# A change to a kernel

A Trainium2 kernel in raw Bass. Each change is traced through the code before it is run; then its result is given, and at the end why.

## The inputs

From the reference program:

~~~python
kernel_name = 'mk_seq_preln_d1_jaxref_r8_727b3c'
_drawn_inputs = setup_inputs
def setup_inputs(seed: int=0):
    np.random.seed(seed)
    _w = jnp.asarray
    def _L0_attn_setup():
        import jax, jax.numpy as jnp
        import numpy as np
        EMBED_DIM = 128
        NUM_HEADS = 16
        HEAD_DIM = EMBED_DIM // NUM_HEADS
        FEATURE_EPS = 1e-06
        DEN_EPS = 1e-06
        key = jax.random.key(seed)
        k_x, k_qw, k_qb, k_ow, k_ob = jax.random.split(key, 5)
        b, l = (2, 256)
        x = jax.random.normal(k_x, (b, l, EMBED_DIM), dtype=jnp.float32)
        s = 1.0 / np.sqrt(EMBED_DIM)
        qkv_w = jax.random.uniform(k_qw, (3 * EMBED_DIM, EMBED_DIM), minval=-s, maxval=s, dtype=jnp.float32)
        qkv_b = jax.random.uniform(k_qb, (3 * EMBED_DIM,), minval=-s, maxval=s, dtype=jnp.float32)
        out_w = jax.random.uniform(k_ow, (EMBED_DIM, EMBED_DIM), minval=-s, maxval=s, dtype=jnp.float32)
        out_b = jax.random.uniform(k_ob, (EMBED_DIM,), minval=-s, maxval=s, dtype=jnp.float32)
        return {'x': x, 'qkv_w': qkv_w, 'qkv_b': qkv_b, 'out_w': out_w, 'out_b': out_b}
    _L0_attn_in = _L0_attn_setup()
    def _L0_ffn_setup():
        import jax, jax.numpy as jnp
        import numpy as np
        B, S, D, E, K = (4, 256, 128, 8, 2)
        H = 4 * D
        key = jax.random.key(seed)
        k0, k1, k2, k3 = jax.random.split(key, 4)
        x = jax.random.normal(k0, (B, S, D), dtype=jnp.float32)
        router_w = jax.random.normal(k1, (E, D), dtype=jnp.float32) * 0.02
        w1 = jax.random.normal(k2, (E, H, D), dtype=jnp.float32) * 0.02
        w2 = jax.random.normal(k3, (E, D, H), dtype=jnp.float32) * 0.02
        return {'x': x, 'router_w': router_w, 'w1': w1, 'w2': w2}
    _L0_ffn_in = _L0_ffn_setup()
    _d = {'L0_attn_x': _L0_attn_in['x'], 'L0_attn_qkv_w': _L0_attn_in['qkv_w'], 'L0_attn_qkv_b': _L0_attn_in['qkv_b'], 'L0_attn_out_w': _L0_attn_in['out_w'], 'L0_attn_out_b': _L0_attn_in['out_b'], 'L0_ffn_router_w': _L0_ffn_in['router_w'], 'L0_ffn_w1': _L0_ffn_in['w1'], 'L0_ffn_w2': _L0_ffn_in['w2']}
    _x0 = _d['L0_attn_x']
    _d['L0_attn_x'] = jax.random.normal(jax.random.fold_in(jax.random.key(seed), 1), (4, 512, 128), dtype=_x0.dtype)
    del _x0
    return _d
def setup_inputs(seed=0):
    import zlib
    import numpy as np
    out = dict(_drawn_inputs(seed))
    spreads = {}
    factors = {'L0_ffn_router_w': 5.241, 'L0_ffn_w1': 4.622, 'L0_ffn_w2': 4.574}
    for name, (base, spread) in spreads.items():
        noise = np.random.default_rng([zlib.crc32(name.encode()), seed]).standard_normal(out[name].shape)
        drawn = base * np.exp(spread * noise) if base else spread * noise
        out[name] = jnp.asarray(drawn.astype(out[name].dtype))
    for name, factor in factors.items():
        out[name] = (out[name] * factor).astype(out[name].dtype)
    return out
~~~

## The kernel

This version passes the check below. Parts that the changes do not touch are left out, as marked.

~~~python
from contextlib import ExitStack
import numpy as np
import concourse.bass as bass
from concourse import mybir
P = 128
F32 = mybir.dt.float32
F32R = mybir.dt.float32r
BF16 = mybir.dt.bfloat16
I32 = mybir.dt.int32
ALU = mybir.AluOpType
ACT = mybir.ActivationFunctionType
AX = mybir.AxisListType
B, L, D = 4, 512, 128
HEADS, HD = 16, 8
E, H, TOPK = 8, 512, 2
T = B * L
TB = L // P
NT = T // P
HC = H // P
STEPS = 1 + HD
CAP = T + P
TILES = (TOPK * T - E) // P + E
FULL_AFTER = [-(-(TOPK * L * b - E * (P - 1)) // P) for b in (B - 2, B - 1)]
PART_ENDS = (*FULL_AFTER, TILES)
PARTS = len(PART_ENDS)
ROW = D + 2
NOWHERE = float(1 << 20)
LN_EPS, FEATURE_EPS, DEN_EPS = 1e-5, 1e-6, 1e-6
KVS, CUMS, PRODS = 4, 3, 3
W1S = 3
WARM_UP = 14
RING = 6
def constants():
    i = np.arange(P)
    tok = (np.arange(NT)[None, :, None] * P + i[:, None, None] + T * np.arange(TOPK)[None, None, :])
    head = i // HD
    head32 = (head[:, None] == np.arange(32)[None, :])
    cols = [
# ... lines 39 to 41 left out
        np.tile(np.eye(HD).reshape(1, -1), (P, 1)),
        tok.reshape(P, -1),
        np.tile(float(E) - np.arange(E), (P, 1)),
        np.tile(float(CAP) * np.arange(E), (P, 1)),
        np.tile(np.arange(TILES), (P, 1)),
    ]
    return np.ascontiguousarray(np.concatenate([c.astype(np.float32) for c in cols], axis=1))
CONST_WIDTHS = dict(ident=P, earlier=P, head=32, eye=HD * HD, dest=NT * TOPK, falling=E, first=E, number=TILES)
def block_kernel(nc, x, qkv_wT, qkv_bT, out_wT, out_b, router_wT, w1T, w2T, const, out):
    with ExitStack() as ctx:
        def sb(name, shape, dt=F32):
            return ctx.enter_context(nc.sbuf_tensor(name, shape, dt))
        def sem(name):
            return ctx.enter_context(nc.semaphore(name))
        ps = ctx.enter_context(nc.psum_tensor("ps", [P, 8, 512], F32))
        XV_B, Q_B, REP_B, NUM_B, DEN_B, BACK_B = 0, 1, 3, 5, 6, 7
        REPS = 2
        qT = [ps[:, Q_B], ps[:, Q_B + 1]]
        ROWS_B, HID_B, RES_BS = 0, REP_B, (Q_B + 1, NUM_B)
        cst = sb("cst", [P, sum(CONST_WIDTHS.values())])
        at, cs = 0, {}
        for name, width in CONST_WIDTHS.items():
            cs[name] = cst[:, at:at + width]
            at += width
        x_tok = sb("x_tok", [P, NT, D])
        x2 = sb("x2", [P, NT, D])
        rows = sb("rows", [P, NT, TOPK, ROW])
        w_qkv = sb("w_qkv", [P, 3 * D])
# ... lines 70 to 78 left out
        earlier = sb("earlier", [P, P], BF16)
# ... lines 80 to 83 left out
        shift = sb("shift", [P, 2, TB])
# ... lines 85 to 113 left out
        first_row = sb("first_row", [P, E], BF16)
        mine = sb("mine", [P, TB, TOPK, E])
        slots = sb("slots", [P, NT, TOPK], I32)
        count = sb("count", [P, E])
        count_up = sb("count_up", [P, E], I32)
        taken = sb("taken", [P, E])
        room = sb("room", [P, E])
        took = sb("took", [P, E])
        tiles_i = sb("tiles_i", [P, E], I32)
        tiles_e = sb("tiles_e", [P, E])
        tiles_end = sb("tiles_end", [P, E])
        tiles_at = sb("tiles_at", [P, E])
        pad_row = sb("pad_row", [P, E], I32)
        ahead = sb("ahead", [P, E, TILES])
        begun = sb("begun", [P, E, TILES])
        start_e = sb("start_e", [P, E, TILES])
        own = sb("own", [P, E, TILES])
        behind = sb("behind", [P, E, TILES])
        begun_n = sb("begun_n", [P, TILES])
        tile_row = sb("tile_row", [P, TILES], I32)
        tile_w = sb("tile_w", [P, TILES], I32)
        padding = sb("padding", [P, ROW])
        xs = [sb(f"xs{i}", [P, ROW]) for i in range(RING)]
        dest = [sb(f"dest{i}", [P, 1], I32) for i in range(RING)]
# ... lines 138 to 141 left out
        yk = sb("yk", [P, TOPK, NT, D])
        sorted_rows = nc.dram_tensor("sorted_rows", (E * CAP, ROW), F32, kind="Internal").ap()
        results = nc.dram_tensor("results", (TOPK * T, D), F32, kind="Internal").ap()
        results_v = results.rearrange("(k b t p) d -> b p k t d", k=TOPK, b=B, p=P)
        x_v = x.rearrange("b (t p) d -> b p t d", p=P)
        out_v = out.rearrange("b (t p) d -> b p t d", p=P)
        s_x = [sem(f"s_xload{b}") for b in range(B)]
        s_wa, s_cst, s_w1, s_w2 = sem("s_wa"), sem("s_cst"), sem("s_w1"), sem("s_w2")
        s_set_dve, s_set_pool = sem("s_set_dve"), sem("s_set_pool")
# ... lines 151 to 161 left out
        s_cnt, s_tab, s_pad = sem("s_cnt"), sem("s_tab"), sem("s_pad")
        s_xs = [sem(f"s_xs{i}") for i in range(RING)]
        s_ys = [sem(f"s_ys{i}") for i in range(RING)]
        s_rowsp, s_rowsT, s_w1e = sem("s_rowsp"), sem("s_rowsT"), sem("s_w1e")
        s_hidp, s_hid, s_resp, s_res, s_dest = sem("s_hidp"), sem("s_hid"), sem("s_resp"), sem("s_res"), sem("s_dest")
        s_back = [[sem(f"s_back{b}_{k}") for k in range(TOPK)] for b in range(B)]
        s_fin, s_out = sem("s_fin"), sem("s_out")
        LN_STEPS = 4
        ROUTE, TAB, RANKS_AT = 18, 20, 256
        TAB_ROWS = TAB - 3
        PEELED = RING * -(-(FULL_AFTER[-1] + 1) // RING)
        assert FULL_AFTER[-1] < PEELED and TILES - PEELED >= 3 and RING % 2 == 0
        POOL_KVS = (1, 2, 4, 6, 8)
        def kvs_before(b, s, pool):
            return b * (len(POOL_KVS) if pool else HD - len(POOL_KVS)) + sum((t in POOL_KVS) == pool for t in range(1, s + 1))
        def later(b, s, n):
            b, s = divmod(STEPS * b + s + n, STEPS)
            return (b, s) if b < B else None
        def pool_makes(step):
            return step is not None and step[1] in POOL_KVS
        def dve_makes(step):
            return step is not None and step[1] > 0 and step[1] not in POOL_KVS
        def counts(part):
            return ps[:, BACK_B if part == 0 else DEN_B, 0:E]
        def pad(engine, e):
            engine.wait_ge(s_tab, TAB * (PARTS - 1) + 2)
            row = engine.value_load(pad_row[0:1, e:e + 1], min_val=e * CAP, max_val=e * CAP + T)
            engine.dma_start(sorted_rows[bass.ds(row, P), :], padding[:]).then_inc(s_pad, 16)
        def table_ready(engine, j):
            for part, begin in enumerate((0, *PART_ENDS[:-1])):
                if isinstance(j, int) and j == begin:
                    engine.wait_ge(s_tab, TAB * part + TAB_ROWS)
        def scans_before(g):
            return STEPS * (g // HD) + g % HD + 2
        block = ctx.enter_context(nc.Block())
        @block.sync
        def _(sp):
            sp.dma_start(x_tok[:, 0:TB, :], x_v[0]).then_inc(s_x[0], 16)
            sp.dma_start(cst[:], const).then_inc(s_cst, 16)
            for dst, src in ((w_qkv, qkv_wT), (b_qkv, qkv_bT), (w_out, out_wT), (b_out, out_b), (w_rt, router_wT)):
                sp.dma_start(dst[:], src).then_inc(s_wa, 16)
            for b in range(1, B):
                sp.dma_start(x_tok[:, TB * b:TB * b + TB, :], x_v[b]).then_inc(s_x[b], 16)
            sp.dma_start(w1[:], w1T).then_inc(s_w1, 16)
            sp.dma_start(w2[:], w2T).then_inc(s_w2, 16)
            def load(j, t, m):
                table_ready(sp, j)
                if isinstance(j, int) and j == 0:
                    for b in range(B - 2):
                        sp.wait_ge(s_sort[b], 16 * TB * TOPK)
                elif isinstance(j, int) and j == PART_ENDS[0]:
                    sp.wait_ge(s_sort[B - 2], 16 * TB * TOPK)
                elif isinstance(j, int) and j == PART_ENDS[1]:
                    sp.wait_ge(s_sort[B - 1], 16 * TB * TOPK)
                    sp.wait_ge(s_pad, 16 * E)
                if not isinstance(m, int) or m > 0:
                    sp.wait_ge(s_res, j - RING + 1)
                    sp.wait_ge(s_dest, j - RING + 1)
                row = sp.value_load(tile_row[0:1, bass.ds(j, 1)], min_val=0, max_val=E * CAP - P)
                sp.dma_start(xs[t][:], sorted_rows[bass.ds(row, P), :]).then_inc(s_xs[t], 16)
            for j in range(PEELED):
                if j in (PART_ENDS[1] - 3, PART_ENDS[1] - 2):
                    for e in range(2):
                        pad(sp, 2 * (j - PART_ENDS[1] + 3) + e)
                load(j, j % RING, j // RING)
            with sp.Fori(PEELED // RING, TILES // RING) as m:
                for t in range(RING):
                    load(m * RING + t, t, m)
            for j in range(TILES // RING * RING, TILES):
                load(j, j % RING, j // RING)
            for t in range(RING):
                sp.wait_ge(s_ys[t], 16 * len(range(t, TILES, RING)))
            for b in range(B):
                sp.dma_start(yk[:, 0, TB * b:TB * b + TB, :], results_v[b][:, 0]).then_inc(s_back[b][0], 16)
                sp.dma_start(yk[:, 1, TB * b:TB * b + TB, :], results_v[b][:, 1]).then_inc(s_back[b][1], 16)
            for b in range(B):
                sp.wait_ge(s_fin, TOPK * (b + 1))
                sp.dma_start(out_v[b], x2[:, TB * b:TB * b + TB, :]).then_inc(s_out, 16)
            sp.wait_ge(s_out, 16 * B)
        @block.gpsimd
        def _(pool):
            def layernorm_scale(n, k, s_mv, s_rs):
                pool.wait_ge(s_mv, TB * (k + 1))
                pool.tensor_scalar(veps[:, n], mv[:, n, :, 1], LN_EPS, None, ALU.add).then_inc(s_rs, 1)
                pool.wait_ge(s_rs, LN_STEPS * k + 1)
                pool.tensor_tensor(rstd[:, n], veps[:, n], power[:], ALU.pow).then_inc(s_rs, 1)
                pool.wait_ge(s_rs, LN_STEPS * k + 2)
                pool.tensor_tensor(shift[:, n], mv[:, n, :, 0], rstd[:, n], ALU.mult).then_inc(s_rs, 1)
                pool.wait_ge(s_rs, LN_STEPS * k + 3)
                pool.tensor_scalar(shift[:, n], shift[:, n], -1.0, None, ALU.mult).then_inc(s_rs, 1)
            def front(b):
                if b > 0:
                    pool.wait_ge(s_xn1, TB * b)
                layernorm_scale(0, b, s_mv1, s_rs1)
            def residual_bias(b):
                if b == 0:
                    pool.wait_ge(s_wa, 16 * 5)
                pool.wait_ge(s_x[b], 16)
                pool.tensor_tensor(x2[:, TB * b:TB * b + TB, :], x_tok[:, TB * b:TB * b + TB, :],
                                   b_out[:].unsqueeze(1).to_broadcast([P, TB, D]), ALU.add).then_inc(s_xb, 1)
            def key_value(b, s):
                g = HD * b + s - 1
# ... lines 264 to 269 left out
            def back(b):
                if b > 0:
                    pool.wait_ge(s_xn2, TB * b)
                layernorm_scale(1, b, s_mv2, s_rs2)
# ... lines 274 to 344 left out
            def front_xT(b):
                act.wait_ge(s_xTp, b + 1)
                if b > 0:
                    act.wait_ge(s_qp, b)
                act.copy(xnT[:], ps[:, XV_B]).then_inc(s_xT, 1)
# ... lines 350 to 358 left out
            def keys_eps(b):
                act.wait_ge(s_set_pool, 6)
                act.wait_ge(s_k, b + 1)
                act.activation(kT[:, b % 2], kT[:, b % 2], ACT.Identity, bias=feature_eps[:, 0:1]).then_inc(s_keps, 1)
            def front_q(b):
                act.wait_ge(s_qp, b + 1)
                act.activation(qT[b % 2], qT[b % 2], ACT.Relu, bias=b_qkv[:, 0:1]).then_inc(s_q, 1)
            def replicated(b, s):
                g = HD * b + s - 1
                act.wait_ge(s_repp, g + 1)
                here = kvs_before(b, s, True)
                if here > 2:
                    act.wait_ge(s_kv_p, here - 2)
                act.copy(vrep[:, here % 2], ps[:, REP_B + g % REPS]).then_inc(s_rep, 1)
            def rden_out(b):
                act.wait_ge(s_rdp, b + 1)
                if b > 0:
                    act.wait_ge(s_att, b)
                act.copy(rden_rep[:], ps[:, DEN_B]).then_inc(s_rdr, 1)
            def back_x2(b):
                act.wait_ge(s_yp, b + 1)
                act.copy(x2[:, TB * b:TB * b + TB, :], ps[:, BACK_B].rearrange("p (t d) -> p t d", d=D)).then_inc(s_x2, 1)
            def back_norm(b):
                act.wait_ge(s_rs2, LN_STEPS * (b + 1))
                for t in range(TB):
                    src = x2[:, TB * b + t].unsqueeze(1).to_broadcast([P, TOPK, D])
                    act.activation(rows[:, TB * b + t, :, 0:D], src, ACT.Identity, bias=shift[:, 1, t:t + 1],
                                   scale=rstd[:, 1, t:t + 1]).then_inc(s_xn2, 1)
            def back_x2T(b):
                act.wait_ge(s_x2Tp, b + 1)
                if b > 0:
                    act.wait_ge(s_lgp, b)
                act.copy(xn2T[:], ps[:, BACK_B]).then_inc(s_x2T, 1)
            def back_logits(b):
                act.wait_ge(s_lgp, b + 1)
                if b > 0:
                    act.wait_ge(s_rt, ROUTE * (b - 1) + 13)
                act.copy(logit, ps[:, BACK_B, 0:TB * E].rearrange("p (t e) -> p t e", e=E)).then_inc(s_lg, 1)
            def back_exp(b):
                act.wait_ge(s_rt, ROUTE * b + 13)
                act.activation(expd[:], below[:], ACT.Exp).then_inc(s_exp, 1)
            def rows_out(j, t):
                act.wait_ge(s_rowsp, j + 1)
                if not isinstance(j, int) or j >= 2:
                    act.wait_ge(s_hidp, j - 1)
                act.copy(xsT[t % 2][:], ps[:, ROWS_B + t % 2, 0:P]).then_inc(s_rowsT, 1)
# ... lines 405 to 439 left out
            def hidden(j, t):
                act.wait_ge(s_hidp, j + 1)
                if not isinstance(j, int) or j >= 2:
                    act.wait_ge(s_resp, j - 1)
                act.activation(hid[t % 2][:], ps[:, HID_B + t % 2], ACT.Gelu).then_inc(s_hid, 1)
# ... lines 445 to 466 left out
        def _(pe):
# ... lines 468 to 484 left out
            def front_q(b):
                if b >= 2:
                    pe.wait_ge(s_prod, STEPS * (b - 1))
                pe.matmul(qT[b % 2], w_qkv[:, 0:D], xnT[:], start=True, stop=True).then_inc(s_qp, 1)
# ... lines 489 to 538 left out
            def back_out(b):
                pe.wait_ge(s_att, b + 1)
                for t in range(TB):
                    mm = pe.matmul(ps[:, BACK_B, D * t:D * t + D], attT[:, P * t:P * t + P], w_out[:],
                                   start=False, stop=True, skip_group_check=True)
                mm.then_inc(s_yp, 1)
            def back_transpose(b):
                pe.wait_ge(s_x2, b + 1)
                pe.wait_ge(s_xn2, TB * (b + 1))
                for t in range(TB):
                    mm = pe.transpose(ps[:, BACK_B, P * t:P * t + P], rows[:, TB * b + t, 0, 0:D], cs["ident"])
                mm.then_inc(s_x2Tp, 1)
            def back_logits(b):
                pe.wait_ge(s_x2T, b + 1)
                for t in range(TB):
                    mm = pe.matmul(ps[:, BACK_B, E * t:E * t + E], xn2T[:, P * t:P * t + P], w_rt[:],
                                   start=True, stop=True)
                mm.then_inc(s_lgp, 1)
            def back_rank(b):
                pe.wait_ge(s_set_pool, 4)
                pe.wait_ge(s_set_dve, 6)
                pe.wait_ge(s_lg, b + 1)
                pe.wait_ge(s_rt, ROUTE * b + 12)
                at = ps[:, BACK_B, RANKS_AT:RANKS_AT + TB * E].rearrange("p (t e) -> p t e", e=E)
                pe.matmul(at, ones[0:1, :], first_row[0:1, :].unsqueeze(1).to_broadcast([1, TB, E]), start=True,
# ... lines 564 to 574 left out
            def count_rows(part):
                batches = B - 2 + part
                if part == 0:
                    pe.wait_ge(s_rt, ROUTE * (B - 3) + 14)
                elif part == 1:
                    pe.wait_ge(s_rdr, B)
                else:
                    pe.wait_ge(s_tab, TAB * (part - 1) + 1)
                pe.wait_ge(s_rt, ROUTE * (batches - 1) + 12)
                for t in range(TB * batches):
                    mm = pe.matmul(counts(part), ones[:], chosen[:, t], start=(t == 0), stop=(t == TB * batches - 1))
                mm.then_inc(s_cnt, 1)
            def rows_in(j, t, m):
                pe.wait_ge(s_xs[t], 16 * (m + 1))
                if not isinstance(j, int) or j >= 2:
                    pe.wait_ge(s_rowsT, j - 1)
                pe.transpose(ps[:, ROWS_B + t % 2, 0:P], xs[t][:, 0:D], cs["ident"]).then_inc(s_rowsp, 1)
            def up(j, t):
                pe.wait_ge(s_rowsT, j + 1)
                pe.wait_ge(s_w1e, j + 1)
                if isinstance(j, int) and j < 2:
                    pe.wait_ge(s_kv_d, kvs_before(B - 1, HD, False))
                    pe.wait_ge(s_rep, kvs_before(B - 1, HD, True))
                if not isinstance(j, int) or j >= 2:
                    pe.wait_ge(s_hid, j - 1)
                for c in range(HC):
                    mm = pe.matmul(ps[:, HID_B + t % 2, P * c:P * c + P], w1e[t % W1S][:, P * c:P * c + P],
                                   xsT[t % 2][:], start=True, stop=True)
                mm.then_inc(s_hidp, 1)
# ... lines 604 to 679 left out
        def _(dve):
            def statistics(src, n, k, s_st, s_mv):
                for t in range(TB):
                    dve.bn_stats(st[:, n, t], src[:, TB * k + t]).then_inc(s_st, 1)
                for t in range(TB):
                    dve.wait_ge(s_st, TB * k + t + 1)
                    dve.bn_aggr(mv[:, n, t], st[:, n, t]).then_inc(s_mv, 1)
            def front_statistics(b):
                dve.wait_ge(s_x[b], 16)
                if b > 0:
                    dve.wait_ge(s_rs1, LN_STEPS * b)
                statistics(x_tok, 0, b, s_st1, s_mv1)
            def normalise(dst, src, n, t):
                return dve.tensor_scalar(dst, src, mv[:, n, t, 0:1], rstd[:, n, t:t + 1], ALU.subtract, ALU.mult)
            def front_norm(b):
                dve.wait_ge(s_rs1, LN_STEPS * b + 2)
                for t in range(TB):
                    normalise(xn[:, t], x_tok[:, TB * b + t], 0, t).then_inc(s_xn1, 1)
            def back_norm(b):
                dve.wait_ge(s_rs2, LN_STEPS * b + 2)
                for t in range(TB):
                    src = x2[:, TB * b + t].unsqueeze(1).to_broadcast([P, TOPK, D])
                    normalise(rows[:, TB * b + t, :, 0:D], src, 1, t).then_inc(s_xn2, 1)
            def front_vlo(b):
                dve.wait_ge(s_vh, b + 1)
                if b >= 2:
                    dve.wait_ge(s_repp, HD * (b - 1))
                dve.scalar_tensor_tensor(out=v_lo[:, b % 2], in0=ps[:, XV_B], scalar=b_qkv[:, 2:3], in1=v_hi[:, b % 2],
                                         op0=ALU.add, op1=ALU.subtract).then_inc(s_vl, 1)
            def keys_eps(b):
                dve.wait_ge(s_k, b + 1)
                dve.tensor_scalar(kT[:, b % 2], kT[:, b % 2], FEATURE_EPS, None, ALU.add).then_inc(s_keps, 1)
            def key_value(b, s):
                g = HD * b + s - 1
                dve.wait_ge(s_keps, b + 1)
                dve.wait_ge(s_repp, g + 1)
                if g >= KVS:
                    dve.wait_ge(s_cum, scans_before(g - KVS))
                dve.tensor_tensor(kv[:, g % KVS], kT[:, b % 2], ps[:, REP_B + g % REPS], ALU.mult).then_inc(s_kv_d, 1)
# ... lines 719 to 744 left out
            def den_max(b):
                dve.wait_ge(s_sum, STEPS * b + 1)
                dve.tensor_scalar(den[:], ps[:, DEN_B, 0:P], DEN_EPS, None, ALU.max).then_inc(s_den, 1)
            def den_reciprocal(b):
                dve.wait_ge(s_den, b + 1)
                if b > 0:
                    dve.wait_ge(s_rdp, b)
                dve.reciprocal(rden[:], den[:]).then_inc(s_rden, 1)
            def back_divide(b):
                dve.wait_ge(s_sum, STEPS * (b + 1))
                dve.wait_ge(s_rdr, b + 1)
                if b > 0:
                    dve.wait_ge(s_yp, b)
                dve.tensor_tensor(attT[:], ps[:, NUM_B], rden_rep[:], ALU.mult).then_inc(s_att, 1)
            def back_statistics(b):
                dve.wait_ge(s_x2, b + 1)
                if b > 0:
                    dve.wait_ge(s_rs2, LN_STEPS * b)
                statistics(x2, 1, b, s_st2, s_mv2)
            def spread_e(ap, n):
                return ap.unsqueeze(2).to_broadcast([P, TB, n])
# ... lines 766 to 776 left out
            def route(b, first, last):
                for n in range(first, last):
                    if n > 0 or b > 0:
                        dve.wait_ge(s_rt, ROUTE * b + n)
                    if n == 0:
                        dve.wait_ge(s_lg, b + 1)
                    if n < 5:
                        ins = pick(n, 0, logit)
                    elif n == 5:
                        ins = dve.scalar_tensor_tensor(out=logit2[:], in0=sel[:, :, 0], scalar=-3e38, in1=logit,
                                                       op0=ALU.mult, op1=ALU.add)
                    elif n < 11:
                        ins = pick(n - 6, 1, logit2[:])
                    elif n == 11:
                        ins = dve.tensor_tensor(chosen[:, TB * b:TB * b + TB], sel[:, :, 0], sel[:, :, 1], ALU.add)
                    elif n == 12:
                        if b > 0:
                            dve.wait_ge(s_exp, b)
                        ins = dve.tensor_tensor(below[:], score_all[:], spread_e(tops[:, :, 0], E + TOPK), ALU.subtract)
                    elif n == 13:
                        dve.wait_ge(s_rank, b + 1)
                        ranks = ps[:, BACK_B, RANKS_AT:RANKS_AT + TB * E].rearrange("p (t e) -> p t e", e=E)
                        ins = dve.tensor_tensor(mine[:], ranks.unsqueeze(2).to_broadcast([P, TB, TOPK, E]), sel[:],
                                                ALU.mult)
                    elif n == 14:
                        ins = dve.tensor_reduce(slots[:, TB * b:TB * b + TB], mine[:], AX.X, ALU.max)
                    elif n == 15:
                        dve.wait_ge(s_exp, b + 1)
                        ins = dve.tensor_reduce(total[:], expd[:, :, 0:E], AX.X, ALU.add)
                    elif n == 16:
                        ins = dve.reciprocal(rtotal[:], total[:])
                    else:
                        ins = dve.tensor_tensor(rows[:, TB * b:TB * b + TB, :, D], expd[:, :, E:],
                                                spread_e(rtotal[:], TOPK), ALU.mult)
                    ins.then_inc(s_rt, 1)
            def table_step(part, n):
                begin, end = (0, *PART_ENDS)[part:part + 2]
                tiles = end - begin
                def by_tile(ap):
                    return ap.unsqueeze(2).to_broadcast([P, E, tiles])
                def to_front(ap):
                    return ap[:, :, 0:tiles].rearrange("p e i -> p i e")
                if n == 0:
                    dve.wait_ge(s_cnt, part + 1)
                    return dve.tensor_copy(count[:], counts(part))
                if n == 1:
                    return dve.tensor_tensor(pad_row[:], count[:], cs["first"], ALU.add)
                if n == 2:
                    return dve.tensor_scalar(count_up[:], count[:], float(P - 1) if part == PARTS - 1 else 0.0, None,
                                             ALU.add)
                if n == 3:
                    return dve.tensor_single_scalar(tiles_i[:], count_up[:], 7, ALU.logical_shift_right)
                if n == 4:
                    return dve.tensor_copy(tiles_e[:], tiles_i[:])
                if n == 5:
                    return dve.tensor_tensor(tiles_e[:], tiles_e[:], taken[:], ALU.subtract)
                if n == 6:
                    return dve.tensor_tensor_scan(tiles_end[:], tiles_e[:], tiles_e[:], 0.0, ALU.add, ALU.bypass)
                if n == 7:
                    return dve.tensor_tensor(tiles_at[:], tiles_end[:], tiles_e[:], ALU.subtract)
                if n == 8:
                    return dve.tensor_tensor(ahead[:, :, 0:tiles],
                                             cs["number"][:, 0:tiles].unsqueeze(1).to_broadcast([P, E, tiles]),
                                             by_tile(tiles_at[:]), ALU.subtract)
                if n == 9:
                    return dve.tensor_scalar(begun[:, :, 0:tiles], ahead[:, :, 0:tiles], 0.0, None, ALU.is_ge)
                if n == 10:
                    return dve.tensor_tensor(behind[:, :, 0:tiles], ahead[:, :, 0:tiles], by_tile(taken[:]), ALU.add)
                if n == 11:
                    return dve.scalar_tensor_tensor(out=start_e[:, :, 0:tiles], in0=behind[:, :, 0:tiles],
                                                    scalar=float(P), in1=by_tile(count[:]), op0=ALU.mult, op1=ALU.min)
                if n == 12:
                    return dve.tensor_tensor(start_e[:, :, 0:tiles], start_e[:, :, 0:tiles], by_tile(cs["first"]),
                                             ALU.add)
                if n == 13:
                    return dve.tensor_tensor(own[:, :, 0:tiles], start_e[:, :, 0:tiles], begun[:, :, 0:tiles], ALU.mult)
                if n == 14:
                    return dve.tensor_reduce(tile_row[:, begin:end], to_front(own), AX.X, ALU.max)
                if n == 15:
                    return dve.tensor_reduce(begun_n[:, 0:tiles], to_front(begun), AX.X, ALU.add)
                if n == 16:
                    return dve.tensor_scalar(tile_w[:, begin:end], begun_n[:, 0:tiles], float(H), float(-H), ALU.mult,
                                             ALU.add)
                if n == 17:
                    return dve.tensor_scalar(room[:], tiles_at[:], -1.0, float(tiles), ALU.mult, ALU.add)
                if n == 18:
                    return dve.scalar_tensor_tensor(out=took[:], in0=room[:], scalar=0.0, in1=tiles_e[:], op0=ALU.max,
                                                    op1=ALU.min)
                return dve.tensor_tensor(taken[:], taken[:], took[:], ALU.add)
            def table(part, first, last):
                for n in range(first, last):
                    if part == 0 and n == 0:
                        dve.wait_ge(s_set_pool, 2)
                    else:
                        dve.wait_ge(s_tab, TAB * part + n)
                    table_step(part, n).then_inc(s_tab, 1)
            def first_weights(j, t):
                table_ready(dve, j)
                w = dve.value_load(tile_w[0:1, bass.ds(j, 1)], min_val=0, max_val=(E - 1) * H)
                if not isinstance(j, int) or j >= W1S:
                    dve.wait_ge(s_hidp, j - W1S + 1)
                dve.tensor_copy(w1e[t % W1S][:], w1[:, bass.ds(w, H)]).then_inc(s_w1e, 1)
            def weigh(j, t, m):
                dve.wait_ge(s_xs[t], 16 * (m + 1))
                if not isinstance(m, int) or m > 0:
                    dve.wait_ge(s_ys[t], 16 * m)
                dve.tensor_copy(dest[t][:], xs[t][:, D + 1:D + 2]).then_inc(s_dest, 1)
                dve.wait_ge(s_resp, j + 1)
                dve.tensor_scalar(ys[t][:], ps[:, RES_BS[t % 2], 0:D], xs[t][:, D:D + 1], None, ALU.mult).then_inc(s_res, 1)
            front_statistics(0)
            dve.wait_ge(s_cst, 16)
            dve.tensor_copy(spread[:], cs["ident"].rearrange("p (h e) -> p e h", e=HD).unsqueeze(3)
                            .to_broadcast([P, HD, HEADS, HD])).then_inc(s_set_dve, 1)
            front_norm(0)
            dve.tensor_tensor(gather[:], cs["head"][:, 0:HEADS].unsqueeze(1).unsqueeze(3).to_broadcast([P, HD, HEADS, HD]),
                              cs["eye"].rearrange("p (e f) -> p e f", e=HD).unsqueeze(2).to_broadcast([P, HD, HEADS, HD]),
                              ALU.mult).then_inc(s_set_dve, 1)
            dve.tensor_copy(spread_den[:], cs["ident"].rearrange("p (c k) -> p c k", c=TB)[:, :, 0:HEADS].unsqueeze(3)
                            .to_broadcast([P, TB, HEADS, HD])).then_inc(s_set_dve, 1)
            dve.tensor_copy(rows[:, :, :, D + 1], cs["dest"].rearrange("p (t k) -> p t k", k=TOPK)).then_inc(s_set_dve, 1)
            dve.tensor_copy(earlier[:], cs["earlier"]).then_inc(s_set_dve, 1)
            dve.tensor_copy(first_row[:], cs["first"]).then_inc(s_set_dve, 1)
# ... lines 899 to 956 left out
            for j in range(PEELED):
# ... lines 958 to 966 left out
                    route(B - 1, 6 * (j - 3), 6 * (j - 2))
                if j == 4:
                    route(B - 1, 12, 13)
                    table(1, 15, TAB)
                if j == 5:
                    route(B - 1, 13, ROUTE)
                if 6 <= j <= 9:
                    table(2, 5 * (j - 6), min(5 * (j - 5), TAB_ROWS))
                weigh(j, j % RING, j // RING)
            with dve.Fori(PEELED // RING, TILES // RING) as m:
                for t in range(RING):
                    first_weights(m * RING + t + W1S, t)
                    weigh(m * RING + t, t, m)
            for j in range(TILES // RING * RING, TILES):
                if j + W1S < TILES:
                    first_weights(j + W1S, j)
                weigh(j, j % RING, j // RING)
            for b in range(B):
                here = x2[:, TB * b:TB * b + TB, :]
                for k in range(TOPK):
                    dve.wait_ge(s_back[b][k], 16)
                    if k > 0:
                        dve.wait_ge(s_fin, TOPK * b + k)
                    dve.tensor_tensor(here, here, yk[:, k, TB * b:TB * b + TB, :], ALU.add).then_inc(s_fin, 1)
_OUT = (B, L, D)
def kernel(L0_attn_x, L0_attn_qkv_w, L0_attn_qkv_b, L0_attn_out_w, L0_attn_out_b, L0_ffn_router_w, L0_ffn_w1, L0_ffn_w2):
    import concourse.bacc as bacc
    from concourse.bass_utils import run_bass_kernel_spmd
    arrays = dict(
        x=L0_attn_x,
        qkv_wT=np.transpose(L0_attn_qkv_w),
        qkv_bT=np.transpose(np.reshape(L0_attn_qkv_b, (3, D))),
        out_wT=np.transpose(L0_attn_out_w),
        out_b=np.broadcast_to(np.reshape(L0_attn_out_b, (1, D)), (P, D)),
        router_wT=np.transpose(L0_ffn_router_w),
        w1T=np.reshape(np.transpose(L0_ffn_w1, (2, 0, 1)), (D, E * H)),
        w2T=np.reshape(np.transpose(np.reshape(L0_ffn_w2, (E, D, HC, P)), (3, 0, 2, 1)), (P, E * HC * D)),
        const=constants(),
    )
    nc = bacc.Bacc("TRN2", target_bir_lowering=False, num_devices=1)
    args = {}
    for name in list(arrays):
        arrays[name] = np.ascontiguousarray(arrays[name])
        args[name] = nc.dram_tensor(name, arrays[name].shape, F32, kind="ExternalInput").ap()
    out = nc.dram_tensor("out", _OUT, F32, kind="ExternalOutput").ap()
    block_kernel(nc, out=out, **args)
    r = run_bass_kernel_spmd(nc, [arrays], core_ids=[0])
    return r.results[0]["out"]
~~~

## The check

Each version is built for the chip and then run in the instruction-level simulator with its race detector on. The run must end, and the outputs must be finite and agree with the reference within bounds. A version can fail by a data race, a semaphore race, a deadlock, NaN or inf, wrong values, a read of memory that it has not written, or a refusal by the build. The simulator fills memory that was never written with NaN and refuses most reads of bytes that still belong to an earlier tile.

## Change 1, to the kernel above

~~~diff
--- before.py
+++ after.py
@@ -23,7 +23,9 @@
 FULL_AFTER = [-(-(TOPK * L * b - E * (P - 1)) // P) for b in (B - 2, B - 1)]
 PART_ENDS = (*FULL_AFTER, TILES)
 PARTS = len(PART_ENDS)
+EARLY_TILES = (TOPK * L * (B - 1) - E) // P + E
 ROW = D + 2
+LEVEL = 1 << (E * CAP).bit_length()
 NOWHERE = float(1 << 20)
 LN_EPS, FEATURE_EPS, DEN_EPS = 1e-5, 1e-6, 1e-6
 KVS, CUMS, PRODS = 4, 3, 3
@@ -42,11 +44,12 @@
         np.tile(np.eye(HD).reshape(1, -1), (P, 1)),
         tok.reshape(P, -1),
         np.tile(float(E) - np.arange(E), (P, 1)),
-        np.tile(float(CAP) * np.arange(E), (P, 1)),
+        np.tile(np.concatenate([float(CAP) * np.arange(E), LEVEL + float(CAP) * np.arange(E)]), (P, 1)),
         np.tile(np.arange(TILES), (P, 1)),
     ]
+    assert LEVEL > E * CAP
     return np.ascontiguousarray(np.concatenate([c.astype(np.float32) for c in cols], axis=1))
-CONST_WIDTHS = dict(ident=P, earlier=P, head=32, eye=HD * HD, dest=NT * TOPK, falling=E, first=E, number=TILES)
+CONST_WIDTHS = dict(ident=P, earlier=P, head=32, eye=HD * HD, dest=NT * TOPK, falling=E, first=2 * E, number=TILES)
 def block_kernel(nc, x, qkv_wT, qkv_bT, out_wT, out_b, router_wT, w1T, w2T, const, out):
     with ExitStack() as ctx:
         def sb(name, shape, dt=F32):
@@ -63,6 +66,7 @@
         for name, width in CONST_WIDTHS.items():
             cs[name] = cst[:, at:at + width]
             at += width
+        seg_first, cs["first"] = cs["first"], cs["first"][:, 0:E]
         x_tok = sb("x_tok", [P, NT, D])
         x2 = sb("x2", [P, NT, D])
         rows = sb("rows", [P, NT, TOPK, ROW])
@@ -114,22 +118,27 @@
         first_row = sb("first_row", [P, E], BF16)
         mine = sb("mine", [P, TB, TOPK, E])
         slots = sb("slots", [P, NT, TOPK], I32)
-        count = sb("count", [P, E])
-        count_up = sb("count_up", [P, E], I32)
-        taken = sb("taken", [P, E])
+        count = sb("count", [P, 2 * E])
+        limit = sb("limit", [P, 2 * E])
+        count_up = sb("count_up", [P, 2 * E], I32)
+        tiles_i = sb("tiles_i", [P, 2 * E], I32)
+        tiles_up = sb("tiles_up", [P, 2 * E])
+        taken = sb("taken", [P, 2 * E])
+        tiles_e = sb("tiles_e", [P, 2 * E])
+        tiles_end = sb("tiles_end", [P, 2 * E])
+        tiles_at = sb("tiles_at", [P, 2 * E])
         room = sb("room", [P, E])
         took = sb("took", [P, E])
-        tiles_i = sb("tiles_i", [P, E], I32)
-        tiles_e = sb("tiles_e", [P, E])
-        tiles_end = sb("tiles_end", [P, E])
-        tiles_at = sb("tiles_at", [P, E])
         pad_row = sb("pad_row", [P, E], I32)
-        ahead = sb("ahead", [P, E, TILES])
-        begun = sb("begun", [P, E, TILES])
-        start_e = sb("start_e", [P, E, TILES])
-        own = sb("own", [P, E, TILES])
-        behind = sb("behind", [P, E, TILES])
+        ahead = sb("ahead", [P, 2 * E, TILES])
+        begun = sb("begun", [P, 2 * E, TILES])
+        behind = sb("behind", [P, 2 * E, TILES])
+        start_e = sb("start_e", [P, 2 * E, TILES])
+        own = sb("own", [P, 2 * E, TILES])
+        key = sb("key", [P, TILES])
+        second = sb("second", [P, TILES])
         begun_n = sb("begun_n", [P, TILES])
+        of_expert = sb("of_expert", [P, TILES])
         tile_row = sb("tile_row", [P, TILES], I32)
         tile_w = sb("tile_w", [P, TILES], I32)
         padding = sb("padding", [P, ROW])
@@ -167,8 +176,15 @@
         s_back = [[sem(f"s_back{b}_{k}") for k in range(TOPK)] for b in range(B)]
         s_fin, s_out = sem("s_fin"), sem("s_out")
         LN_STEPS = 4
-        ROUTE, TAB, RANKS_AT = 18, 20, 256
-        TAB_ROWS = TAB - 3
+        ROUTE, RANKS_AT = 18, 256
+        LISTS = ["count", "up", "shift", "tiles_up", "tiles", "end", "at", "ahead", "begun", "behind", "clip", "start",
+                 "own"]
+        TABLE_STEPS = [LISTS + ["row", "begun_n", "weights", "room", "took", "taken"]] * (PARTS - 1) + [
+            ["count", "pad_row", "limit"] + LISTS[1:4] + ["second_taken"] + LISTS[4:] + ["key", "second", "second_row", "begun_n",
+                                                                              "of_expert", "second_weights"]]
+        TAB_AT = [sum(len(steps) for steps in TABLE_STEPS[:part]) for part in range(PARTS)]
+        TAB_ROWS = [steps.index("weights" if part < PARTS - 1 else "second_weights") + 1
+                    for part, steps in enumerate(TABLE_STEPS)]
         PEELED = RING * -(-(FULL_AFTER[-1] + 1) // RING)
         assert FULL_AFTER[-1] < PEELED and TILES - PEELED >= 3 and RING % 2 == 0
         POOL_KVS = (1, 2, 4, 6, 8)
@@ -184,13 +200,13 @@
         def counts(part):
             return ps[:, BACK_B if part == 0 else DEN_B, 0:E]
         def pad(engine, e):
-            engine.wait_ge(s_tab, TAB * (PARTS - 1) + 2)
+            engine.wait_ge(s_tab, TAB_AT[-1] + 2)
             row = engine.value_load(pad_row[0:1, e:e + 1], min_val=e * CAP, max_val=e * CAP + T)
             engine.dma_start(sorted_rows[bass.ds(row, P), :], padding[:]).then_inc(s_pad, 16)
         def table_ready(engine, j):
             for part, begin in enumerate((0, *PART_ENDS[:-1])):
                 if isinstance(j, int) and j == begin:
-                    engine.wait_ge(s_tab, TAB * part + TAB_ROWS)
+                    engine.wait_ge(s_tab, TAB_AT[part] + TAB_ROWS[part])
         def scans_before(g):
             return STEPS * (g // HD) + g % HD + 2
         block = ctx.enter_context(nc.Block())
@@ -229,14 +245,22 @@
                     load(m * RING + t, t, m)
             for j in range(TILES // RING * RING, TILES):
                 load(j, j % RING, j // RING)
+            def results_in(b):
+                for k in range(TOPK):
+                    sp.dma_start(yk[:, k, TB * b:TB * b + TB, :], results_v[b][:, k]).then_inc(s_back[b][k], 16)
+            def store(b):
+                sp.wait_ge(s_fin, TOPK * (b + 1))
+                sp.dma_start(out_v[b], x2[:, TB * b:TB * b + TB, :]).then_inc(s_out, 16)
+            for t in range(RING):
+                sp.wait_ge(s_ys[t], 16 * len(range(t, EARLY_TILES, RING)))
+            for b in range(B - 1):
+                results_in(b)
+            for b in range(B - 1):
+                store(b)
             for t in range(RING):
                 sp.wait_ge(s_ys[t], 16 * len(range(t, TILES, RING)))
-            for b in range(B):
-                sp.dma_start(yk[:, 0, TB * b:TB * b + TB, :], results_v[b][:, 0]).then_inc(s_back[b][0], 16)
-                sp.dma_start(yk[:, 1, TB * b:TB * b + TB, :], results_v[b][:, 1]).then_inc(s_back[b][1], 16)
-            for b in range(B):
-                sp.wait_ge(s_fin, TOPK * (b + 1))
-                sp.dma_start(out_v[b], x2[:, TB * b:TB * b + TB, :]).then_inc(s_out, 16)
+            results_in(B - 1)
+            store(B - 1)
             sp.wait_ge(s_out, 16 * B)
         @block.gpsimd
         def _(pool):
@@ -579,7 +603,7 @@
                 elif part == 1:
                     pe.wait_ge(s_rdr, B)
                 else:
-                    pe.wait_ge(s_tab, TAB * (part - 1) + 1)
+                    pe.wait_ge(s_tab, TAB_AT[part - 1] + 1)
                 pe.wait_ge(s_rt, ROUTE * (batches - 1) + 12)
                 for t in range(TB * batches):
                     mm = pe.matmul(counts(part), ones[:], chosen[:, t], start=(t == 0), stop=(t == TB * batches - 1))
@@ -809,67 +833,88 @@
                         ins = dve.tensor_tensor(rows[:, TB * b:TB * b + TB, :, D], expd[:, :, E:],
                                                 spread_e(rtotal[:], TOPK), ALU.mult)
                     ins.then_inc(s_rt, 1)
-            def table_step(part, n):
+            def table_step(part, step):
                 begin, end = (0, *PART_ENDS)[part:part + 2]
                 tiles = end - begin
+                final = part == PARTS - 1
+                segs = 2 * E if final else E
+                now = slice(E, 2 * E) if final else slice(0, E)
                 def by_tile(ap):
-                    return ap.unsqueeze(2).to_broadcast([P, E, tiles])
+                    return ap[:, 0:segs].unsqueeze(2).to_broadcast([P, segs, tiles])
+                def lists(ap):
+                    return ap[:, 0:segs, 0:tiles]
                 def to_front(ap):
-                    return ap[:, :, 0:tiles].rearrange("p e i -> p i e")
-                if n == 0:
-                    dve.wait_ge(s_cnt, part + 1)
-                    return dve.tensor_copy(count[:], counts(part))
-                if n == 1:
-                    return dve.tensor_tensor(pad_row[:], count[:], cs["first"], ALU.add)
-                if n == 2:
-                    return dve.tensor_scalar(count_up[:], count[:], float(P - 1) if part == PARTS - 1 else 0.0, None,
+                    return lists(ap).rearrange("p e i -> p i e")
+                if step == "count":
+                    return dve.tensor_copy(count[:, now], counts(part))
+                if step == "pad_row":
+                    return dve.tensor_tensor(pad_row[:], count[:, now], cs["first"], ALU.add)
+                if step == "limit":
+                    return dve.tensor_copy(limit[:].rearrange("p (l e) -> p l e", e=E),
+                                           count[:, now].unsqueeze(1).to_broadcast([P, 2, E]))
+                if step == "up":
+                    return dve.tensor_scalar(count_up[:, 0:segs], count[:, 0:segs], float(P - 1) if final else 0.0, None,
                                              ALU.add)
-                if n == 3:
-                    return dve.tensor_single_scalar(tiles_i[:], count_up[:], 7, ALU.logical_shift_right)
-                if n == 4:
-                    return dve.tensor_copy(tiles_e[:], tiles_i[:])
-                if n == 5:
-                    return dve.tensor_tensor(tiles_e[:], tiles_e[:], taken[:], ALU.subtract)
-                if n == 6:
-                    return dve.tensor_tensor_scan(tiles_end[:], tiles_e[:], tiles_e[:], 0.0, ALU.add, ALU.bypass)
-                if n == 7:
-                    return dve.tensor_tensor(tiles_at[:], tiles_end[:], tiles_e[:], ALU.subtract)
-                if n == 8:
-                    return dve.tensor_tensor(ahead[:, :, 0:tiles],
-                                             cs["number"][:, 0:tiles].unsqueeze(1).to_broadcast([P, E, tiles]),
-                                             by_tile(tiles_at[:]), ALU.subtract)
-                if n == 9:
-                    return dve.tensor_scalar(begun[:, :, 0:tiles], ahead[:, :, 0:tiles], 0.0, None, ALU.is_ge)
-                if n == 10:
-                    return dve.tensor_tensor(behind[:, :, 0:tiles], ahead[:, :, 0:tiles], by_tile(taken[:]), ALU.add)
-                if n == 11:
-                    return dve.scalar_tensor_tensor(out=start_e[:, :, 0:tiles], in0=behind[:, :, 0:tiles],
-                                                    scalar=float(P), in1=by_tile(count[:]), op0=ALU.mult, op1=ALU.min)
-                if n == 12:
-                    return dve.tensor_tensor(start_e[:, :, 0:tiles], start_e[:, :, 0:tiles], by_tile(cs["first"]),
+                if step == "shift":
+                    return dve.tensor_single_scalar(tiles_i[:, 0:segs], count_up[:, 0:segs], P.bit_length() - 1,
+                                                    ALU.logical_shift_right)
+                if step == "tiles_up":
+                    return dve.tensor_copy(tiles_up[:, 0:segs], tiles_i[:, 0:segs])
+                if step == "second_taken":
+                    return dve.tensor_copy(taken[:, E:], tiles_up[:, 0:E])
+                if step == "tiles":
+                    return dve.tensor_tensor(tiles_e[:, 0:segs], tiles_up[:, 0:segs], taken[:, 0:segs], ALU.subtract)
+                if step == "end":
+                    return dve.tensor_tensor_scan(tiles_end[:, 0:segs], tiles_e[:, 0:segs], tiles_e[:, 0:segs], 0.0,
+                                                  ALU.add, ALU.bypass)
+                if step == "at":
+                    return dve.tensor_tensor(tiles_at[:, 0:segs], tiles_end[:, 0:segs], tiles_e[:, 0:segs], ALU.subtract)
+                if step == "ahead":
+                    return dve.tensor_tensor(lists(ahead), cs["number"][:, 0:tiles].unsqueeze(1)
+                                             .to_broadcast([P, segs, tiles]), by_tile(tiles_at), ALU.subtract)
+                if step == "begun":
+                    return dve.tensor_scalar(lists(begun), lists(ahead), 0.0, None, ALU.is_ge)
+                if step == "behind":
+                    return dve.tensor_tensor(lists(behind), lists(ahead), by_tile(taken), ALU.add)
+                if step == "clip":
+                    return dve.scalar_tensor_tensor(out=lists(start_e), in0=lists(behind), scalar=float(P),
+                                                    in1=by_tile(limit if final else count), op0=ALU.mult, op1=ALU.min)
+                if step == "start":
+                    return dve.tensor_tensor(lists(start_e), lists(start_e), by_tile(seg_first), ALU.add)
+                if step == "own":
+                    return dve.tensor_tensor(lists(own), lists(start_e), lists(begun), ALU.mult)
+                if step == "row":
+                    return dve.tensor_reduce(tile_row[:, begin:end], to_front(own), AX.X, ALU.max)
+                if step == "key":
+                    return dve.tensor_reduce(key[:, 0:tiles], to_front(own), AX.X, ALU.max)
+                if step == "second":
+                    return dve.tensor_scalar(second[:, 0:tiles], key[:, 0:tiles], float(LEVEL), None, ALU.is_ge)
+                if step == "second_row":
+                    return dve.scalar_tensor_tensor(out=tile_row[:, begin:end], in0=second[:, 0:tiles],
+                                                    scalar=float(-LEVEL), in1=key[:, 0:tiles], op0=ALU.mult, op1=ALU.add)
+                if step == "begun_n":
+                    return dve.tensor_reduce(begun_n[:, 0:tiles], to_front(begun), AX.X, ALU.add)
+                if step == "of_expert":
+                    return dve.scalar_tensor_tensor(out=of_expert[:, 0:tiles], in0=second[:, 0:tiles],
+                                                    scalar=float(-E), in1=begun_n[:, 0:tiles], op0=ALU.mult, op1=ALU.add)
+                if step in ("weights", "second_weights"):
+                    expert = begun_n if step == "weights" else of_expert
+                    return dve.tensor_scalar(tile_w[:, begin:end], expert[:, 0:tiles], float(H), float(-H), ALU.mult,
                                              ALU.add)
-                if n == 13:
-                    return dve.tensor_tensor(own[:, :, 0:tiles], start_e[:, :, 0:tiles], begun[:, :, 0:tiles], ALU.mult)
-                if n == 14:
-                    return dve.tensor_reduce(tile_row[:, begin:end], to_front(own), AX.X, ALU.max)
-                if n == 15:
-                    return dve.tensor_reduce(begun_n[:, 0:tiles], to_front(begun), AX.X, ALU.add)
-                if n == 16:
-                    return dve.tensor_scalar(tile_w[:, begin:end], begun_n[:, 0:tiles], float(H), float(-H), ALU.mult,
-                                             ALU.add)
-                if n == 17:
-                    return dve.tensor_scalar(room[:], tiles_at[:], -1.0, float(tiles), ALU.mult, ALU.add)
-                if n == 18:
-                    return dve.scalar_tensor_tensor(out=took[:], in0=room[:], scalar=0.0, in1=tiles_e[:], op0=ALU.max,
-                                                    op1=ALU.min)
-                return dve.tensor_tensor(taken[:], taken[:], took[:], ALU.add)
+                if step == "room":
+                    return dve.tensor_scalar(room[:], tiles_at[:, 0:E], -1.0, float(tiles), ALU.mult, ALU.add)
+                if step == "took":
+                    return dve.scalar_tensor_tensor(out=took[:], in0=room[:], scalar=0.0, in1=tiles_e[:, 0:E],
+                                                    op0=ALU.max, op1=ALU.min)
+                assert step == "taken"
+                return dve.tensor_tensor(taken[:, 0:E], taken[:, 0:E], took[:], ALU.add)
             def table(part, first, last):
-                for n in range(first, last):
+                for n in range(first, min(last, len(TABLE_STEPS[part]))):
                     if part == 0 and n == 0:
                         dve.wait_ge(s_set_pool, 2)
                     else:
-                        dve.wait_ge(s_tab, TAB * part + n)
-                    table_step(part, n).then_inc(s_tab, 1)
+                        dve.wait_ge(s_tab, TAB_AT[part] + n)
+                    table_step(part, TABLE_STEPS[part][n]).then_inc(s_tab, 1)
             def first_weights(j, t):
                 table_ready(dve, j)
                 w = dve.value_load(tile_w[0:1, bass.ds(j, 1)], min_val=0, max_val=(E - 1) * H)
@@ -967,27 +1012,30 @@
                     route(B - 1, 6 * (j - 3), 6 * (j - 2))
                 if j == 4:
                     route(B - 1, 12, 13)
-                    table(1, 15, TAB)
+                    table(1, 15, len(TABLE_STEPS[1]))
                 if j == 5:
                     route(B - 1, 13, ROUTE)
-                if 6 <= j <= 9:
-                    table(2, 5 * (j - 6), min(5 * (j - 5), TAB_ROWS))
+                if 6 <= j <= 10:
+                    table(2, 5 * (j - 6), 5 * (j - 5))
                 weigh(j, j % RING, j // RING)
             with dve.Fori(PEELED // RING, TILES // RING) as m:
                 for t in range(RING):
                     first_weights(m * RING + t + W1S, t)
                     weigh(m * RING + t, t, m)
-            for j in range(TILES // RING * RING, TILES):
-                if j + W1S < TILES:
-                    first_weights(j + W1S, j)
-                weigh(j, j % RING, j // RING)
-            for b in range(B):
+            def finish(b):
                 here = x2[:, TB * b:TB * b + TB, :]
                 for k in range(TOPK):
                     dve.wait_ge(s_back[b][k], 16)
                     if k > 0:
                         dve.wait_ge(s_fin, TOPK * b + k)
                     dve.tensor_tensor(here, here, yk[:, k, TB * b:TB * b + TB, :], ALU.add).then_inc(s_fin, 1)
+            for j in range(TILES // RING * RING, TILES):
+                if j + W1S < TILES:
+                    first_weights(j + W1S, j)
+                weigh(j, j % RING, j // RING)
+                if 0 <= j - (TILES - B + 1) < B - 1:
+                    finish(j - (TILES - B + 1))
+            finish(B - 1)
 _OUT = (B, L, D)
 def kernel(L0_attn_x, L0_attn_qkv_w, L0_attn_qkv_b, L0_attn_out_w, L0_attn_out_b, L0_ffn_router_w, L0_ffn_w1, L0_ffn_w2):
     import concourse.bacc as bacc
~~~

### Trace

1. Hunks in order.
 - Constants: EARLY_TILES and LEVEL are new; the `first` columns double to 2E, and `seg_first` keeps all 16 while `cs["first"]` keeps 8.
 - Buffers: the table buffers grow to 2E lists; `limit`, `tiles_up`, `key`, `second`, `of_expert` are new.
 - Step lists: TAB becomes TABLE_STEPS, TAB_AT, TAB_ROWS.
 - `pad`, `table_ready`, `count_rows`: new `s_tab` thresholds.
 - SP tail: results of batches 0..2 are fetched after EARLY_TILES tiles, batch 3 after all.
 - DVE: `table_step` is rewritten by name, `table` clips `last`, the calls at j=4 and 6..10 change, and `finish(b)` is interleaved in the last trips.

2. Numbers. T=2048, E=8, CAP=2176, TILES=4088//128+8=39. FULL_AFTER: ceil(1032/128)=9 and ceil(2056/128)=17, so PART_ENDS=(9,17,39), and PEELED=18. EARLY_TILES=3064//128+8=31. E*CAP=17408 has bit length 15, so LEVEL=32768.

3. Step counts. LISTS has 13 names. Parts 0 and 1 have 19 steps. The last has 3+3+1+9+6=22. TAB_AT=[0,19,38]; TAB_ROWS=[16,16,22]. `pad` waits for 40, after `count` and `pad_row` of part 2, which matches. `count_rows(2)` waits `TAB_AT[1]+1`=20, the read of part 1's counts, so its write after read in DEN_B is covered.

4. Does every table step still run? Part 1's tail is `table(1, 15, 19)`. Part 2 at j=6..10 gives steps 0-4, 5-9, 10-14, 15-19, 20-21, with `min(last, len(...))` clipping 25 to 22. Tile 17 weights are needed when j is about 14, and SP's load of 17 comes after the pads of j=14 and 15. Both follow j=10. The part 0 call is in lines left out; the clip protects an end of 20.

5. Are the second lists right? In part 2, `count[:, 0:E]` holds part 1's copy, which `count_rows(1)` sums over batches 0..2; `now` is E:2E and holds all four. After rounding up, list e has ceil(c3/128)-taken tiles and list 8+e has ceil(c4/128)-ceil(c3/128), since `second_taken` copies `tiles_up[:, 0:E]` before `tiles` reads it. `limit` holds c4 twice, written before `clip`. A tile that straddles c3 starts at a multiple of 128 below c4 and is read whole. Surplus tiles clip to c4, the padding rows.

6. Decoding. The largest begun list wins: key is at most 32768+17408=50176, exact in fp32. `second` is 1 from LEVEL up, and `second_row` removes LEVEL. `begun_n` is 1..16 and `of_expert` takes 8 away, so `tile_w` stays in 0..7*512. In the first E lists a key is below 17408. Values hold.

7. Initial contents: `taken[:, 0:E]` is read in part 0 behind `s_set_pool` 2, whose fill is in lines left out. `taken[:, E:]` is written by `second_taken` before use, and `count[:, E:]`, `limit`, `tiles_up` likewise.

8. Ordering of each step on DVE. The Trainium skill says that a same-engine read after write is not made safe by the DVE drain. Every step but the very first waits `TAB_AT[part] + n`, the full count of earlier steps: at part 2, n=0, it is 38=19+19. Chain intact within the table.

9. What went with the removed block? The old n==0 branch read:
 `dve.wait_ge(s_cnt, part + 1)`
 `return dve.tensor_copy(count[:], counts(part))`.
 The new one is `if step == "count": return dve.tensor_copy(count[:, now], counts(part))`. The wait is absent there. Does `table` hold it now? For part 0, n 0 it waits `s_set_pool` 2 only; otherwise `s_tab` only. `s_cnt` is still incremented by `mm.then_inc(s_cnt, 1)` in `count_rows`, and no printed line waits on it.

10. Does something else order PE's count matmuls before this read? `s_tab` is incremented by DVE itself, so it says nothing of PE. Part 0: PE writes BACK_B columns 0:8 after `s_rt` 18+14=32 and 30, which are DVE's own route steps of batch 1; these order PE after DVE, not the reverse. Eight accumulating matmuls follow. Part 1: PE writes DEN_B after `s_rdr` 4 and `s_rt` 36+12=48, twelve matmuls. Part 2: PE needs `s_tab` 20 and `s_rt` 54+12=66. DVE reaches 66 at j=4 by `route(B - 1, 6, 12)`, and reads DEN_B at j=6. Between them stand `weigh(4)` and `weigh(5)`, waiting `s_resp` 5 and 6. Whether those PE instructions come after `count_rows(2)` depends on PE's call order, which is left out. The DVE calls of part 0 and part 1's start are left out as well.

11. So the question is whether incidental waits cover all three reads. The direct edge of all three is gone, and each count needs DVE's latest chosen rows shortly before. A read that runs early takes PSUM that PE is writing, in the same bank and partitions; the Trainium skill states that a TensorE write against a VectorE access of one bank and quadrant is a collision that hardware does not arbitrate. An early read would also give wrong tile rows, but the unordered pair comes first.

12. SP tail. `s_ys[0]` threshold is 16*6=96 (tiles 0..30), others 80. Is the count exact? `weigh` waits `s_ys[t]` 16*m before it refills `ys[t]`, so sends of a slot are serial. All rows of batches 0..2 lie in the first sum ceil(c3/128) ≤ 31 tiles. Later sends write batch 3 destinations only, while the fetch reads batches 0..2.

13. Deadlock in the interleave? `finish(0)` runs after `weigh(36)` and waits `s_back[0][k]`. SP has first to issue load 38, which needs `s_res` and `s_dest` 33, met after j=32. Tiles 0..30 are already weighed. `finish(1)`, `finish(2)` follow j=37, 38, and `finish(3)` needs all sends, also issued. `s_fin` rises 2 per batch in order. Closed.

14. Legality: the shift is `P.bit_length() - 1`=7 on int32; each new DVE operand lies in SBUF, except `counts(part)`, the one PSUM input of a copy. Growth is about 7 KiB per partition; the total cannot be formed from printed lines.

15. Weighing: the table arithmetic, thresholds and tail hold. The fault met first would be the PSUM count read, step "count", which lost `s_cnt` and is ordered with PE's matmuls by no printed line. Only unseen call placement could cover it, and it would have to do so for three parts. The forecast is a data race on BACK_B or DEN_B.

Verdict before the run: it fails with a data race (chance of passing: 10 in 100).

### Result

The version failed with a data race.

~~~text
PsumBankConflict: PSUM bank conflict (core 0): DVE READ(ps) and the earlier PE WRITE(ps) both use PSUM bank 7, partitions 0-31, and nothing orders them: the earlier instruction is PE instruction #194 and engine DVE is only synchronized with PE instructions through #180.
Prior Instruction I-1751 :  PE Matmult out=[dt.float32@ps_set+3584:[[4096, 128], [1, 8]]] in=[dt.bfloat16@chosen_set+56:[[128, 128], [1, 8]], dt.bfloat16@ones_set:[[128, 128], [1, 128]]] start_tensor_calc=False stop_tensor_calc=True tile_size=(128, 128) tile_position=(0, 0)  update:S[s_cnt]++1
Current Instruction I-3647 : DVE TensorCopy wait:S[s_set_pool]>=2 out=[dt.float32@count_set:[[16, 128], [1, 8]]] in=[dt.float32@ps_set+3584:[[4096, 128], [1, 8]]]  update:S[s_tab]++1
~~~

## Trying a fix

Steps 9 to 11 found this: step "count" lost `dve.wait_ge(s_cnt, part + 1)`. PE #194, the Matmult that updates `s_cnt`, writes bank 7, which is BACK_B, so part 0; DVE's TensorCopy waits only `s_set_pool` 2 and knows PE through #180. Restoring the wait inside the branch covers all three parts.

~~~diff
--- before.py
+++ after.py
@@ -847,4 +847,5 @@
                     return lists(ap).rearrange("p e i -> p i e")
                 if step == "count":
+                    dve.wait_ge(s_cnt, part + 1)
                     return dve.tensor_copy(count[:, now], counts(part))
                 if step == "pad_row":
~~~

Each `count_rows` call raises `s_cnt` once, on its last matmul, so waiting for `part + 1` orders every DVE count read after that part's PE writes. The wait stood at the same place before the change, with the same condition on the PE side, so a new deadlock is unlikely. A remaining risk is a second fault that the conflict hid, in the split last table, the left-out part 0 calls or the interleaved tail, though the trace's arithmetic for them holds. Chance of passing: 85 in 100.

The patched version passed the check.

The run confirms that the program with the wait back in step "count" ends without a race and with outputs in bounds; the patched version was not run on a chip. The patch cures the fault, adds no more order than the kernel had before the change, and gives up no part of the change. No run shows whether parts 1 and 2 needed the wait. No other printed place lost one.

## Why change 1 failed

The rule that decides is in the PSUM page of the Trainium skill: TensorE and VectorE must not be in one bank and quadrant at once. The chip raises `PSUM_COLLISION`, and colliding reads mostly return wrong data.

Before the change the wait in the `n == 0` branch protected these reads. It holds because the increment sits on the last matmul of each group; that page says that engine-attached updates fire on completion and that matmuls complete in order.

The trace in hindsight. The forecast was right. Step 9 decided it by setting the old branch beside the new one, and step 10 by showing in which direction the `s_rt` waits run; both hold. Step 10 left open whether unseen call placement covers the reads. The message settles that for part 0; for parts 1 and 2 it stays open. The pass of the patched version agrees with steps 3 to 8, 12 and 13 in the simulator, though no run tested those hunks alone. Step 7 rested on left-out lines for the first fill of `taken`.

To carry over. When numbered steps are rewritten as named ones, list each wait inside the old branches and find it again in the new ones; then search every semaphore that is still incremented for a remaining waiter, and check that any substitute wait runs from producer to consumer.
